# A change to a kernel

A Trainium2 kernel in Tile for eight cores. Each change is traced through the code before it is run; then its result is given, and at the end why.

## The inputs

From the reference program:

~~~python
kernel_name = 'mk_macaron_d1_jaxref_r4_be4fd2'
~~~

The reference program's inputs, by name, type and shape, before any split over the cores:

~~~text
L0_attn_x: bfloat16 [2, 4096, 256]
L0_attn_Wq: bfloat16 [256, 256]
L0_attn_Wk: bfloat16 [256, 256]
L0_attn_Wv: bfloat16 [256, 256]
L0_attn_Wb: bfloat16 [256, 4]
L0_attn_conv_q_w: bfloat16 [256, 1, 4]
L0_attn_conv_k_w: bfloat16 [256, 1, 4]
L0_attn_conv_v_w: bfloat16 [256, 1, 4]
L0_attn_rms_w: bfloat16 [64]
L0_attn_Wo: bfloat16 [256, 256]
L0_ffn_gate_w: bfloat16 [256, 8]
L0_ffn_w1: bfloat16 [8, 256, 128]
L0_ffn_w2: bfloat16 [8, 128, 256]
L0_ffn_w3: bfloat16 [8, 256, 128]
~~~

## The kernel

This version passes the check below.

~~~python
import contextlib
import itertools
import numpy as np
import ml_dtypes
import concourse.bass as bass
import concourse.tile as tile
from concourse import mybir
ACT = mybir.ActivationFunctionType
OP = mybir.AluOpType
AX = mybir.AxisListType
BF = mybir.dt.bfloat16
F32 = mybir.dt.float32
GROUPS = [list(range(8))]
EPS = 1e-5
LEV = (2, 4, 8, 16, 32, 64)
def input_shard_spec():
    return {"L0_attn_x": (None, ("core_a", "core_b", "hbm"), None)}
def _consts():
    p = np.arange(128)[:, None]
    c = np.arange(128)[None, :]
    cols = {}
    parts = []
    off = 0
    def add(name, arr):
        nonlocal off
        cols[name] = (off, arr.shape[1])
        parts.append(arr.astype(np.float32))
        off += arr.shape[1]
    add("ident", (p == c))
    add("negident", -(p == c).astype(np.float32))
    add("upper", (p <= c))
    bd = ((p // 64) == (c // 64))
    add("bd", bd)
    add("negbd", -bd.astype(np.float32))
    c64 = np.arange(64)[None, :]
    for b in (1,) + LEV:
        blk, e = c64 // b, c64 % b
        col = blk * 2 * b + e
        add("lev%d" % b, ((p // b % 2 == 1) & (p // (2 * b) == col // (2 * b))).astype(np.float32))
    add("ind", ((p // 64) == np.arange(2)[None, :]))
    add("up1", (p == 2 * c64))
    return cols, np.concatenate(parts, axis=1).astype(ml_dtypes.bfloat16)
def even(ap, b):
    return ap.rearrange("p u (n two b) -> p u n two b", two=2, b=b)[:, :, :, 0, :]
def odd(ap, b):
    return ap.rearrange("p u (n two b) -> p u n two b", two=2, b=b)[:, :, :, 1, :]
def ev1(ap, b):
    return ap.rearrange("p (n two b) -> p n two b", two=2, b=b)[:, :, 0, :]
def od1(ap, b):
    return ap.rearrange("p (n two b) -> p n two b", two=2, b=b)[:, :, 1, :]
def merge(*streams):
    live = list(streams)
    while live:
        live = [it for it in live if next(it, live) is not live]
def kernel(tc, ins, outs):
    with contextlib.ExitStack() as st:
        _kernel(tc, ins, outs[0], st)
def _kernel(tc, ins, out, st):
    nc = tc.nc
    cols, carr = _consts()
    cdram = nc.inline_tensor(carr, name="consts_tab")
    pdram = nc.inline_tensor((np.arange(8) > 0).astype(np.float32).reshape(8, 1), name="core_tab")
    zdram = nc.inline_tensor(np.zeros((1, 2048), ml_dtypes.bfloat16), name="zero_tab")
    const = st.enter_context(tc.tile_pool(name="const", bufs=1))
    big = st.enter_context(tc.tile_pool(name="big", bufs=1))
    wk = st.enter_context(tc.tile_pool(name="wk", bufs=2))
    wk3 = st.enter_context(tc.tile_pool(name="wk3", bufs=3))
    ps = st.enter_context(tc.tile_pool(name="ps", bufs=3, space=bass.MemoryType.PSUM))
    psy = st.enter_context(tc.tile_pool(name="psy", bufs=1, space=bass.MemoryType.PSUM))
    dram = st.enter_context(tc.tile_pool(name="dram", bufs=1, space=bass.MemoryType.DRAM))
    att = st.enter_context(tc.tile_pool(name="att", bufs=1))
    cur = [0]
    def T(pool, shape, dt, name, **kw):
        return pool.tile(shape, dt, name="%s_%d" % (name, cur[0]), **kw)
    def psf(shape, dt=F32):
        return ps.tile(shape, dt, tag="f%d" % cur[0], name="mmf")
    def psw(shape, dt=F32):
        return psy.tile(shape, dt, tag="y%d" % cur[0], name="mmy")
    x_sb = big.tile([128, 8, 256], BF, name="x_sb")
    xv = ins["L0_attn_x"].rearrange("b (i p) d -> p b i d", p=128)
    C = const.tile([128, carr.shape[1]], BF, name="C")
    gate = const.tile([128, 2, 8], BF, name="gate")
    w1 = const.tile([128, 2, 8, 128], BF, name="w1")
    w3 = const.tile([128, 2, 8, 128], BF, name="w3")
    w2 = const.tile([128, 8, 256], BF, name="w2")
    wqkv = const.tile([128, 2, 3, 256], BF, name="wqkv")
    wb = const.tile([128, 2, 4], BF, name="wb")
    wo = const.tile([128, 2, 256], BF, name="wo")
    cw = const.tile([128, 6, 4], BF, name="cw")
    rw = const.tile([128, 1], BF, name="rw")
    prmt = const.tile([128, 1], F32, name="prmt")
    nc.sync.dma_start(out=x_sb[:, 2:4, :], in_=xv[:, 0, 2:4])
    nc.scalar.dma_start(out=x_sb[:, 0:2, :], in_=xv[:, 0, 0:2])
    nc.sync.dma_start(out=C[:], in_=cdram[:, :])
    nc.scalar.dma_start(out=gate[:], in_=ins["L0_ffn_gate_w"].rearrange("(k p) e -> p k e", p=128))
    for k in range(2):
        nc.scalar.dma_start(out=w1[:, k], in_=ins["L0_ffn_w1"][:, k * 128:(k + 1) * 128, :].rearrange("e p h -> p e h"))
        nc.sync.dma_start(out=w3[:, k], in_=ins["L0_ffn_w3"][:, k * 128:(k + 1) * 128, :].rearrange("e p h -> p e h"))
    nc.sync.dma_start(out=x_sb[:, 4:8, :], in_=xv[:, 1])
    nc.sync.dma_start(out=w2[:], in_=ins["L0_ffn_w2"].rearrange("e h d -> h e d"))
    for n, nm in enumerate(("q", "k", "v")):
        nc.sync.dma_start(out=cw[:, 2 * n:2 * n + 2, :], in_=ins["L0_attn_conv_%s_w" % nm].rearrange("(k p) o t -> p k (o t)", p=128))
    for n, nm in enumerate(("Wq", "Wk", "Wv")):
        nc.sync.dma_start(out=wqkv[:, :, n, :], in_=ins["L0_attn_" + nm].rearrange("(k p) n -> p k n", p=128))
    nc.sync.dma_start(out=wb[:], in_=ins["L0_attn_Wb"].rearrange("(k p) n -> p k n", p=128))
    nc.sync.dma_start(out=wo[:], in_=ins["L0_attn_Wo"].rearrange("(k p) n -> p k n", p=128))
    rv = ins["L0_attn_rms_w"].rearrange("(p o) -> p o", o=1)
    nc.sync.dma_start(out=rw[0:64], in_=rv)
    nc.sync.dma_start(out=rw[64:128], in_=rv)
    pid = nc.gpsimd.partition_id()
    nc.gpsimd.dma_start(out=prmt[:], in_=pdram[bass.ds(pid, 1), :].to_broadcast([128, 1]))
    vpid = nc.vector.partition_id()
    def cst(name):
        o, n = cols[name]
        return C[:, o:o + n]
    ident = cst("ident")
    identf = const.tile([128, 128], F32, name="identf")
    nhalf = const.tile([128, 16], F32, name="nhalf")
    nc.gpsimd.memset(nhalf[:], -0.5)
    gatef = const.tile([128, 2, 8], F32, name="gatef")
    warm = const.tile([128, 1], F32, name="warm")
    nc.vector.memset(warm[:], 0.0)
    nc.scalar.activation(out=warm[:], in_=warm[:], func=ACT.Silu)
    nc.gpsimd.tensor_copy(out=identf[:], in_=ident)
    nc.gpsimd.tensor_copy(out=gatef[:], in_=gate[:])
    diag = const.tile([128, 6, 4, 128], BF, name="diag")
    wos = const.tile([128, 2, 256], BF, name="wos")
    cwf = const.tile([128, 6, 4], F32, name="cwf")
    rwf = const.tile([128, 1], F32, name="rwf")
    nc.gpsimd.tensor_copy(out=cwf[:], in_=cw[:])
    nc.gpsimd.tensor_copy(out=rwf[:], in_=rw[:])
    for j in (2, 3, 4, 5, 0, 1):
        for t in range(4):
            nc.gpsimd.tensor_scalar(out=diag[:, j, t, :], in0=ident, scalar1=cwf[:, j, t:t + 1], scalar2=None, op0=OP.mult)
    nc.gpsimd.tensor_scalar(out=wos[:], in0=wo[:], scalar1=rwf[:], scalar2=None, op0=OP.mult)
    def rsq(ap):
        sh = list(ap.shape)
        y = T(wk, sh, F32, "rsy")
        t = T(wk, sh, F32, "rst")
        nc.vector.tensor_scalar(out=y[:].bitcast(mybir.dt.int32), in0=ap.bitcast(mybir.dt.int32), scalar1=-0.5, scalar2=float(0x5F3759DF), op0=OP.mult, op1=OP.add)
        for n in range(2):
            nc.vector.scalar_tensor_tensor(out=t[:], in0=ap, scalar=-0.5, in1=y[:], op0=OP.mult, op1=OP.mult)
            nc.vector.tensor_tensor(out=t[:], in0=t[:], in1=y[:], op=OP.mult)
            nc.vector.scalar_tensor_tensor(out=ap if n == 1 else y[:], in0=t[:], scalar=1.5, in1=y[:], op0=OP.add, op1=OP.mult)
    x1 = big.tile([128, 8, 256], F32, name="x1")
    ssqe = big.tile([128, 8, 4], F32, name="ssqe")
    xnT = att.tile([128, 2, 1024], BF, name="xnT")
    kT = att.tile([128, 2, 1024], BF, name="kT")
    qT = att.tile([128, 2, 1024], BF, name="qT")
    qbd = att.tile([128, 2, 2, 512], BF, name="qbd")
    kbd = att.tile([128, 4, 2, 2, 128], BF, name="kbd")
    ATa = att.tile([128, 8, 4, 128], BF, name="ATa")
    Ta = att.tile([128, 8, 4, 128], BF, name="Ta")
    Ua = att.tile([128, 8, 4, 128], BF, name="Ua")
    ktok = att.tile([128, 8, 256], BF, name="ktok")
    kvb = att.tile([128, 8, 2, 256], BF, name="kvb")
    cbv = att.tile([128, 8, 2, 4], F32, name="cbv")
    sall = att.tile([128, 15, 256], BF, name="sall")
    sbd = att.tile([128, 7, 2, 2, 128], BF, name="sbd")
    ybuf = [[att.tile([128, 8, 128], BF, name="ybuf%d_%d" % (m, n)) for n in range(2)] for m in range(2)]
    def zero(ap, n):
        src = zdram[0:1, 0:n].to_broadcast([128, n])
        nc.sync.dma_start(out=ap, in_=src.rearrange("p (a c) -> p a c", a=ap.shape[1]) if len(ap.shape) == 3 else src)
    zero(kbd[:].rearrange("p i a b c -> p (i a b c)"), 2048)
    zero(qbd[:].rearrange("p a b c -> p (a b c)"), 2048)
    for t in (Ta, Ua):
        for b in range(2):
            nc.sync.dma_start(out=t[:, 4 * b:4 * b + 4].rearrange("p t h c -> p (t h) c"), in_=cdram[:, 0:128].unsqueeze(1).to_broadcast([128, 16, 128]))
    for t in ybuf[0] + ybuf[1]:
        nc.sync.dma_start(out=t[:], in_=cdram[:, 0:128].unsqueeze(1).to_broadcast([128, 8, 128]))
    zero(sall[:, 0:7].rearrange("p a b -> p (a b)"), 1792)
    for w in range(2):
        zero(sbd[:, :, w].rearrange("p a c d -> p a (c d)"), 1792)
    def stats(src, t0, nt):
        mv = T(wk, [128, nt, 2], F32, "mv")
        for i in range(nt):
            bst = T(wk3, [128, 6], F32, "bst")
            nc.vector.bn_stats(out=bst[:], in_=src[:, t0 + i, :])
            nc.vector.bn_aggr(out=mv[:, i, :], in_=bst[:])
        rstd = T(wk, [128, nt], F32, "rstd")
        nc.vector.tensor_scalar(out=rstd[:], in0=mv[:, :, 1], scalar1=EPS, scalar2=None, op0=OP.add)
        rsq(rstd[:])
        return mv, rstd
    def norm_T(src, i, mv, rstd, j, dst, sl):
        xn = T(wk3, [128, 256], BF, "xn")
        nc.vector.tensor_scalar(out=xn[:], in0=src[:, i, :], scalar1=mv[:, j, 0:1], scalar2=rstd[:, j:j + 1], op0=OP.subtract, op1=OP.mult)
        pt = psf([128, 2, 128], BF)
        for k in range(2):
            nc.tensor.transpose(pt[:, k, :], xn[:, k * 128:(k + 1) * 128], ident)
        nc.scalar.copy(out=dst[:, :, sl], in_=pt[:])
    def norm_Tf(src, i, mv, rstd, j, dst, sl):
        xf = att.tile([128, 256], F32, name="xf", bufs=2)
        nc.vector.tensor_scalar(out=xf[:], in0=src[:, i, :], scalar1=mv[:, j, 0:1], scalar2=rstd[:, j:j + 1], op0=OP.subtract, op1=OP.mult)
        pt = psf([128, 2, 128], F32)
        for k in range(2):
            nc.tensor.transpose(pt[:, k, :], xf[:, k * 128:(k + 1) * 128], identf[:])
        xTf = att.tile([128, 2, 128], F32, name="xTf", bufs=2)
        nc.scalar.copy(out=xTf[:], in_=pt[:])
        nc.scalar.copy(out=dst[:, :, sl], in_=pt[:])
        return xTf
    def gating(src, t0, nt, exact):
        n = nt * 128
        xT = T(wk, [128, 2, n], BF, "xT")
        mv, rstd = stats(src, t0, nt)
        lg = psf([128, nt, 8])
        for i in range(nt):
            sl = slice(i * 128, i * 128 + 128)
            if exact:
                xx, gw, cl = norm_Tf(src, t0 + i, mv, rstd, i, xT, sl), gatef, slice(0, 128)
            else:
                norm_T(src, t0 + i, mv, rstd, i, xT, sl)
                xx, gw, cl = xT, gate, sl
            for k in range(2):
                nc.tensor.matmul(lg[:, i, :], xx[:, k, cl], gw[:, k, :], start=(k == 0), stop=(k == 1))
        mx = T(wk, [128, nt, 8], F32, "mx")
        for i in range(nt):
            nc.vector.max(out=mx[:, i, :], in_=lg[:, i, :])
        sh = [128, nt, 8]
        d = T(wk, sh, F32, "d")
        nc.vector.tensor_tensor(out=d[:], in0=lg[:], in1=mx[:, :, 0:1].to_broadcast(sh), op=OP.subtract)
        th = T(wk, sh, F32, "th")
        nc.scalar.activation(out=th[:], in_=d[:], func=ACT.Tanh, scale=0.5)
        sel = T(wk, sh, F32, "sel")
        nc.vector.tensor_tensor(out=sel[:], in0=lg[:], in1=mx[:, :, 1:2].to_broadcast(sh), op=OP.is_ge)
        den = T(wk, sh, F32, "den")
        nc.vector.tensor_scalar(out=den[:], in0=th[:], scalar1=-1.0, scalar2=1.0, op0=OP.mult, op1=OP.add)
        ex = T(wk, sh, F32, "ex")
        nc.vector.reciprocal(out=den[:], in_=den[:])
        nc.vector.scalar_tensor_tensor(out=ex[:], in0=th[:], scalar=1.0, in1=den[:], op0=OP.add, op1=OP.mult)
        z = T(wk, [128, nt], F32, "z")
        nc.vector.tensor_reduce(out=z[:], in_=ex[:], axis=AX.X, op=OP.add)
        nc.vector.reciprocal(out=z[:], in_=z[:])
        nc.vector.tensor_tensor(out=sel[:], in0=ex[:], in1=sel[:], op=OP.mult)
        s = T(wk3, sh, BF, "s")
        last = nc.vector.tensor_tensor(out=s[:], in0=sel[:], in1=z[:].unsqueeze(2).to_broadcast(sh), op=OP.mult)
        return xT, s, last
    def experts(src, t0, nt, dst, xTw, sw, off=0, hooks={}):
        n = nt * 128
        xT, s = xTw[:, :, off * 128:off * 128 + n], sw[:, off:off + nt]
        ny = (nt + 1) // 2
        yb = [psw([128, 2, 256]) for _ in range(ny)]
        xsl, hl = {}, {}
        pack = nt <= 2
        def s1(e):
            sb = psf([128, n])
            for i in range(nt):
                nc.tensor.matmul(sb[:, i * 128:(i + 1) * 128], s[:, i, e:e + 1].to_broadcast([128, 128]), ident, start=True, stop=True)
            sbs = T(wk, [128, 1, n], BF, "sbs")
            nc.scalar.copy(out=sbs[:, 0, :], in_=sb[:])
            xs = T(wk, [128, 2, n], BF, "xs")
            nc.vector.tensor_tensor(out=xs[:], in0=xT, in1=sbs[:].to_broadcast([128, 2, n]), op=OP.mult)
            xsl[e] = xs
        def s2(e):
            xs = xsl.pop(e)
            if pack:
                hp = psf([128, 2, n])
                h1, h3 = hp[:, 0, :], hp[:, 1, :]
            else:
                h1, h3 = psf([128, n])[:], psf([128, n])[:]
            for w, hh in ((w1, h1), (w3, h3)):
                for k in range(2):
                    nc.tensor.matmul(hh, w[:, k, e, :], xs[:, k, :], start=(k == 0 and not (pack and w is w3)), stop=(k == 1), skip_group_check=True)
            a = T(wk, [128, n], BF, "a")
            nc.scalar.activation(out=a[:], in_=h1, func=ACT.Silu)
            h = T(wk, [128, n], BF, "h")
            nc.vector.tensor_tensor(out=h[:], in0=h3, in1=a[:], op=OP.mult)
            hl[e] = h
        def s3(e):
            h = hl.pop(e)
            for i in range(nt):
                nc.tensor.matmul(yb[i // 2][:, i % 2, :], h[:, i * 128:(i + 1) * 128], w2[:, e, :],
                                 start=(e == 0 and i % 2 == 0), stop=(e == 7), skip_group_check=True)
        s1(0)
        for e in range(9):
            if e + 1 < 8:
                s1(e + 1)
            if e < 8:
                s2(e)
            if e >= 1:
                s3(e - 1)
            if e in hooks:
                hooks[e]()
        for j in range(ny):
            m = min(2, nt - 2 * j)
            nc.vector.scalar_tensor_tensor(out=dst[:, t0 + 2 * j:t0 + 2 * j + m, :], in0=yb[j][:, 0:m, :], scalar=0.5,
                                           in1=src[:, t0 + 2 * j:t0 + 2 * j + m, :], op0=OP.mult, op1=OP.add)
    us = {}
    hmine = [big.tile([128, 6, 3], BF, name="hmine%d" % b) for b in range(2)]
    hall = [big.tile([128, 8, 18], BF, name="hall%d" % b) for b in range(2)]
    def lnT(t0):
        mv, rstd = stats(x1, t0, 2)
        for i in (1, 0):
            norm_T(x1, t0 + i, mv, rstd, i, xnT, slice((t0 + i) * 128, (t0 + i + 1) * 128))
    def halo(b):
        p = psf([128, 6, 3])
        e = (4 * b + 4) * 128
        for j in range(6):
            for k in range(2):
                nc.tensor.matmul(p[:, j, :], wqkv[:, k, j // 2, (j % 2) * 128:(j % 2) * 128 + 128], xnT[:, k, e - 3:e], start=(k == 0), stop=(k == 1))
        nc.vector.tensor_copy(out=hmine[b][:], in_=p[:])
        with tc.collective(replica_groups=GROUPS, shared_outs=[hall[b][:]], sems=1, stream="s%d" % b) as cc:
            (recv,) = cc.sems
            inc = cc.remote_dma_broadcast_einops(hall[b][:], hmine[b][:].rearrange("p a b -> p (a b)"), remote_sem=recv, repeat="R p f -> S p R f")
            cc.wait_inc(recv, inc, acquire=[hall[b][:]])
    def proj(b, j):
        if b not in us:
            us[b] = T(att, [128, 6, 515], BF, "u")
        p = psf([128, 512])
        for k in range(2):
            nc.tensor.matmul(p[:], wqkv[:, k, j // 2, (j % 2) * 128:(j % 2) * 128 + 128], xnT[:, k, 512 * b:512 * b + 512], start=(k == 0), stop=(k == 1))
        nc.scalar.copy(out=us[b][:, j, 3:515], in_=p[:])
    def halo_in(b):
        nc.vector.tensor_scalar(out=us[b][:, :, 0:3].unsqueeze(1), in0=hall[b][:, bass.ds((vpid + 7) % 8, 1), :].rearrange("p o (a b) -> p o a b", a=6),
                                scalar1=prmt[:, 0:1], scalar2=None, op0=OP.mult)
    def conv(b, j, dst):
        p = psf([128, 512])
        for t in range(4):
            nc.tensor.matmul(p[:], diag[:, j, t, :], us[b][:, j, t:t + 512], start=(t == 0), stop=(t == 3))
        nc.scalar.activation(out=dst, in_=p[:], func=ACT.Silu)
    vTs = {}
    def pmask(name, u):
        return cst(name).bitcast(mybir.dt.int16).rearrange("p (n b) -> p n b", b=1).unsqueeze(1).to_broadcast([128, u, 64, 1])
    def kv1(b):
        cs = slice(512 * b, 512 * b + 512)
        sq = T(att, [128, 2, 512], BF, "sq")
        for j in (2, 3):
            proj(b, j)
        halo_in(b)
        for j in (2, 3):
            conv(b, j, kT[:, j - 2, cs])
        nc.vector.tensor_tensor(out=sq[:], in0=kT[:, :, cs], in1=kT[:, :, cs], op=OP.mult)
        pss = psf([128, 4, 8])
        for i in range(4):
            for k in range(2):
                nc.tensor.matmul(pss[:, i, 4:8], xnT[:, k, (4 * b + i) * 128:(4 * b + i + 1) * 128], wb[:, k, :], start=(k == 0), stop=(k == 1))
            for c in range(2):
                nc.tensor.matmul(pss[:, i, 2 * c:2 * c + 2], sq[:, c, i * 128:(i + 1) * 128], cst("ind"), start=True, stop=True)
        bt = T(wk, [128, 4, 4], F32, "bt")
        nc.scalar.activation(out=bt[:], in_=pss[:, :, 4:8], func=ACT.Tanh, scale=0.5)
        rk = T(wk, [128, 4, 4], F32, "rk")
        nc.vector.tensor_copy(out=rk[:], in_=pss[:, :, 0:4])
        nc.vector.tensor_scalar(out=bt[:], in0=bt[:], scalar1=0.5, scalar2=0.5, op0=OP.mult, op1=OP.add)
        ri = T(wk, [128, 4, 4], F32, "ri")
        nc.vector.reciprocal(out=ri[:], in_=rk[:])
        nc.vector.tensor_tensor(out=cbv[:, 4 * b:4 * b + 4, 0, :], in0=bt[:], in1=ri[:], op=OP.mult)
        vTs[b] = bt, rk
    def kv2(b):
        tl = range(4 * b, 4 * b + 4)
        for i in tl:
            pt = psf([128, 256], BF)
            for k in range(2):
                nc.tensor.transpose(pt[:, k * 128:(k + 1) * 128], kT[:, k, i * 128:(i + 1) * 128], ident)
            nc.scalar.copy(out=ktok[:, i, :], in_=pt[:])
            nc.vector.tensor_tensor(out=kvb[:, i, 0].rearrange("p (h d) -> p h d", h=4), in0=pt[:].rearrange("p (h d) -> p h d", h=4),
                                    in1=cbv[:, i, 0].unsqueeze(2).to_broadcast([128, 4, 64]), op=OP.mult)
        for i in tl:
            pk = psw([128, 2, 128], BF)
            for k in range(2):
                nc.tensor.transpose(pk[:, k, :], kvb[:, i, 0, k * 128:(k + 1) * 128], ident)
            nc.scalar.mul(out=kbd[0:64, i % 4, :, 0, :], in_=pk[0:64], mul=-1.0)
            nc.vector.tensor_scalar(out=kbd[64:128, i % 4, :, 1, :], in0=pk[64:128], scalar1=-1.0, scalar2=None, op0=OP.mult)
        for i in tl:
            pa = psf([128, 4, 128])
            for pr in range(2):
                nc.tensor.matmul(pa[:, 2 * pr:2 * pr + 2, :], kT[:, pr, i * 128:(i + 1) * 128], kbd[:, i % 4, pr], start=True, stop=True)
            nc.scalar.copy(out=ATa[:, i], in_=pa[:])
            nc.vector.copy_predicated(out=odd(Ua[:, i], 1), mask=pmask("up1", 4), data=pa[:].rearrange("p u (n two b) -> p u n two b", two=2, b=1)[:, :, :, 1, :])
        for i in (4 * b, 4 * b + 2):
            pa = psf([128, 2, 4, 64])
            for n in range(2):
                for hh in range(4):
                    nc.tensor.matmul(pa[:, n, hh, :], kbd[:, i % 4 + n, hh // 2, hh % 2, :], ev1(kT[:, hh // 2, (i + n) * 128:(i + n + 1) * 128], 1), start=True, stop=True)
            nc.vector.copy_predicated(out=even(Ta[:, i:i + 2].rearrange("p t h c -> p (t h) c"), 1), mask=pmask("lev1", 8), data=pa[:].rearrange("p t h (n b) -> p (t h) n b", b=1))
    def vtok(b):
        for j in (4, 5):
            proj(b, j)
            yield
        vT = att.tile([128, 2, 512], BF, name="vT")
        for j in (4, 5):
            conv(b, j, vT[:, j - 4, :])
            yield
        bt, rk = vTs[b]
        nc.gpsimd.tensor_tensor(out=rk[:], in0=rk[:], in1=nhalf[:].rearrange("p (a b) -> p a b", a=4), op=OP.pow)
        nc.gpsimd.tensor_tensor(out=cbv[:, 4 * b:4 * b + 4, 1, :], in0=bt[:], in1=rk[:], op=OP.mult)
        for i in range(4):
            pt = psf([128, 256], BF)
            for k in range(2):
                nc.tensor.transpose(pt[:, k * 128:(k + 1) * 128], vT[:, k, i * 128:(i + 1) * 128], ident)
            nc.vector.tensor_tensor(out=kvb[:, 4 * b + i, 1].rearrange("p (h d) -> p h d", h=4), in0=pt[:].rearrange("p (h d) -> p h d", h=4),
                                    in1=cbv[:, 4 * b + i, 1].unsqueeze(2).to_broadcast([128, 4, 64]), op=OP.mult)
            yield
    AQs = {}
    def qpath(b):
        cs = slice(512 * b, 512 * b + 512)
        sq = T(att, [128, 2, 512], BF, "sq")
        for j in (0, 1):
            proj(b, j)
            yield
            conv(b, j, qT[:, j, cs])
            yield
        for h in range(2):
            nc.gpsimd.tensor_copy(out=qbd[64 * h:64 * h + 64, :, h, :], in_=qT[64 * h:64 * h + 64, :, cs])
        nc.gpsimd.tensor_tensor(out=sq[:], in0=qT[:, :, cs], in1=qT[:, :, cs], op=OP.mult)
        AQs[b] = AQ = T(att, [128, 4, 4, 128], BF, "AQ")
        for i in range(4):
            pb = psf([128, 4, 128])
            for pr in range(2):
                nc.tensor.matmul(pb[:, 2 * pr:2 * pr + 2, :], kT[:, pr, (4 * b + i) * 128:(4 * b + i + 1) * 128], qbd[:, pr, :, i * 128:(i + 1) * 128], start=True, stop=True)
            nc.vector.tensor_tensor(out=AQ[:, i], in0=pb[:], in1=cst("upper").unsqueeze(1).to_broadcast([128, 4, 128]), op=OP.mult)
            yield
        psq = psf([128, 4, 4])
        for i in range(4):
            for c in range(2):
                nc.tensor.matmul(psq[:, i, 2 * c:2 * c + 2], sq[:, c, i * 128:(i + 1) * 128], cst("ind"), start=True, stop=True)
        nc.vector.tensor_scalar(out=ssqe[:, 4 * b:4 * b + 4, :], in0=psq[:], scalar1=64.0 * EPS, scalar2=None, op0=OP.mult)
    def levels(pi):
        tl = [(t, h) for t in (2 * pi, 2 * pi + 1) for h in range(4)]
        Tp = Ta[:, 2 * pi:2 * pi + 2].rearrange("p t h c -> p (t h) c")
        Up = Ua[:, 2 * pi:2 * pi + 2].rearrange("p t h c -> p (t h) c")
        for lv, b in enumerate(LEV):
            nb = 64 // b
            y = ybuf[lv % 2][pi % 2]
            py = psf([128, 8, 64])
            for n, (t, h) in enumerate(tl):
                nc.tensor.matmul(py[:, n, :], ATa[:, t, h, :], ev1(Ta[:, t, h, :], b), start=True, stop=True)
            nc.vector.copy_predicated(out=even(y[:], b), mask=cst("lev%d" % b).bitcast(mybir.dt.int16).rearrange("p (n b) -> p n b", b=b).unsqueeze(1).to_broadcast([128, 8, nb, b]),
                                      data=py[:].rearrange("p u (n b) -> p u n b", b=b))
            yield
            if b < 64:
                pT = psf([128, 8, 64])
                for n, (t, h) in enumerate(tl):
                    nc.tensor.matmul(pT[:, n, :], Ua[:, t, h, :], ev1(y[:, n, :], b), start=True, stop=True)
                nc.scalar.copy(out=even(Tp, b), in_=pT[:].rearrange("p u (n b) -> p u n b", b=b))
            pU = psw([128, 8, 64])
            for n, (t, h) in enumerate(tl):
                nc.tensor.matmul(pU[:, n, :], y[:, n, :], od1(Ua[:, t, h, :], b), start=True, stop=True)
            if b < 64:
                nc.scalar.copy(out=odd(Up, b), in_=pU[:].rearrange("p u (n b) -> p u n b", b=b))
            else:
                nc.scalar.copy(out=Up[0:64, :, 64:128], in_=pU[0:64])
            nc.gpsimd.tensor_copy(out=y[:], in_=ident.unsqueeze(1).to_broadcast([128, 8, 128]))
            yield
    WUs, MTs, Xs = {}, {}, {}
    def wu(pi):
        W = T(att, [128, 2, 2, 256], BF, "WU", bufs=2)
        for n in range(2):
            t = 2 * pi + n
            WUs[t] = W[:, n]
            pw = psf([128, 4, 128])
            for h in range(4):
                nc.tensor.matmul(pw[:, h, :], Ua[:, t, h, :], kvb[:, t, :, h * 64:(h + 1) * 64], start=True, stop=True)
            nc.scalar.copy(out=W[:, n].rearrange("p w (h d) -> p h w d", h=4), in_=pw[:].rearrange("p h (w d) -> p h w d", w=2))
        pm = psf([128, 4, 128])
        nc.tensor.matmul(pm[:], ident, cst("negident").unsqueeze(1).to_broadcast([128, 4, 128]), start=True, stop=False, skip_group_check=True)
        for n in range(4):
            t, pr = 2 * pi + n // 2, n % 2
            nc.tensor.matmul(pm[:, n, :], W[:, n // 2, 0, pr * 128:(pr + 1) * 128], ktok[:, t, pr * 128:(pr + 1) * 128], start=False, stop=True, skip_group_check=True)
        MT = T(att, [128, 4, 128], BF, "MT", bufs=2)
        MTs[2 * pi], MTs[2 * pi + 1] = MT[:, 0:2], MT[:, 2:4]
        nc.vector.tensor_tensor(out=MT[:], in0=pm[:], in1=cst("negbd").unsqueeze(1).to_broadcast([128, 4, 128]), op=OP.mult)
    X0 = att.tile([128, 2, 256], BF, name="X0")
    nc.gpsimd.memset(X0[:], 0.0)
    for pr in range(2):
        nc.gpsimd.tensor_copy(out=X0[:, pr, 0:128], in_=ident)
    def chain(t):
        Xo = X0 if t % 4 == 0 else Xs[t]
        Xs[t] = Xo
        px = psw([128, 2, 256])
        Xn = T(att, [128, 2, 256], BF, "Xc", bufs=4)
        for pr in range(2):
            nc.tensor.matmul(px[:, pr, :], MTs[t][:, pr, :], Xo[:, pr, :], start=True, stop=False, skip_group_check=True)
            nc.tensor.matmul(px[:, pr, 128:256], ktok[:, t, pr * 128:(pr + 1) * 128], WUs[t][:, 1, pr * 128:(pr + 1) * 128], start=False, stop=True, skip_group_check=True)
        nc.scalar.copy(out=Xn[:, :, 0:128], in_=px[:, :, 0:128])
        nc.vector.tensor_tensor(out=Xn[:, :, 128:256], in0=px[:, :, 128:256], in1=cst("bd").unsqueeze(1).to_broadcast([128, 2, 128]), op=OP.mult)
        Xs[t + 1] = Xn
    def local(pi):
        b = pi // 2
        AQ = AQs[b][:, 2 * (pi % 2):2 * (pi % 2) + 2]
        pq = psw([128, 2, 2, 128])
        for n in range(2):
            for hh in range(4):
                h = hh % 2
                nc.tensor.matmul(pq[64 * h:64 * h + 64, n, hh // 2, :], WUs[2 * pi + n][:, 0, hh * 64:(hh + 1) * 64], AQ[:, n, hh, :], start=True, stop=True)
        Q = T(att, [128, 2, 2, 128], BF, "QeT")
        nc.vector.tensor_tensor(out=Q[:], in0=qT[:, :, 256 * pi:256 * pi + 256].rearrange("p a (t c) -> p t a c", t=2), in1=pq[:], op=OP.subtract)
        pp = psf([128, 2, 2, 128])
        for n in range(2):
            for pr in range(2):
                nc.tensor.matmul(pp[:, n, pr, :], Xc[2 * pi + n][:, pr, 0:128], Q[:, n, pr, :], start=True, stop=True)
        nc.scalar.copy(out=qT[:, :, 256 * pi:256 * pi + 256].rearrange("p a (t c) -> p t a c", t=2), in_=pp[:])
        po = psf([128, 2, 256])
        for n in range(2):
            t = 2 * pi + n
            for pr in range(2):
                nc.tensor.matmul(po[:, n, pr * 128:(pr + 1) * 128], Q[:, n, pr, :], Xc[t][:, pr, 128:256], start=True, stop=False, skip_group_check=True)
                for h in range(2):
                    hh = 2 * pr + h
                    nc.tensor.matmul(po[:, n, hh * 64:(hh + 1) * 64], AQ[:, n, hh, :], WUs[t][:, 1, hh * 64:(hh + 1) * 64], start=False, stop=True, skip_group_check=True)
        nc.scalar.copy(out=kvb[:, 2 * pi:2 * pi + 2, 0, :], in_=po[:])
    Xc = {}
    def chains(b):
        for pi in (2 * b, 2 * b + 1):
            wu(pi)
            for t in (2 * pi, 2 * pi + 1):
                chain(t)
                Xc[t] = Xs[t]
    smine = [big.tile([128, 2, 2, 64], BF, name="smine%d" % b) for b in range(2)]
    def exchange(b, during=None):
        Xl = Xs.pop(4 * b + 4)
        sm = smine[b]
        for h in range(2):
            hs = slice(64 * h, 64 * h + 64)
            nc.vector.tensor_copy(out=sm[hs, 1], in_=Xl[hs, :, 128 + 64 * h:192 + 64 * h])
        ptp = psf([128, 2, 128], BF)
        for pr in range(2):
            nc.tensor.transpose(ptp[:, pr, :], Xl[:, pr, 0:128], ident)
        for h in range(2):
            hs = slice(64 * h, 64 * h + 64)
            nc.scalar.copy(out=sm[hs, 0], in_=ptp[hs, :, 64 * h:64 * h + 64])
        with tc.collective(replica_groups=GROUPS, shared_outs=[sall[:, 7:15]], sems=1, stream="s%d" % b) as cc:
            (recv,) = cc.sems
            inc = cc.remote_dma_broadcast_einops(sall[:, 7:15], sm[:].rearrange("p w a b -> p (w a b)"), remote_sem=recv, repeat="R p f -> S p R f")
            if during:
                during()
            cc.wait_inc(recv, inc, acquire=[sall[:, 7:15]])
    def combine(b):
        for h in range(2):
            hs = slice(64 * h, 64 * h + 64)
            nc.vector.tensor_copy(out=sbd[hs, :, :, :, 64 * h:64 * h + 64], in_=sall[hs, bass.ds(vpid, 7), :].rearrange("p j (w a b) -> p j w a b", w=2, a=2))
        S = sbd[:, 0, 1]
        for j in range(1, 7):
            pz = psf([128, 2, 128])
            for pr in range(2):
                nc.tensor.matmul(pz[:, pr, :], sbd[:, j, 0, pr, :], S[:, pr, :], start=True, stop=True)
            Sn = T(wk, [128, 2, 128], BF, "Sn", bufs=3)
            nc.vector.tensor_tensor(out=Sn[:], in0=pz[:], in1=sbd[:, j, 1], op=OP.add)
            S = Sn
        return S
    def fin(t0, nt, S0):
        pcs = []
        ms = T(wk, [128, nt, 4], F32, "ms")
        for i in range(0, nt, 2):
            m = min(2, nt - i)
            pc = (psf if i == 0 else psw)([128, m, 256])
            for a in range(m):
                nc.tensor.matmul(pc[:, a, :], ident, kvb[:, t0 + i + a, 0, :], start=True, stop=False, skip_group_check=True)
                for pr in range(2):
                    nc.tensor.matmul(pc[:, a, pr * 128:(pr + 1) * 128], qT[:, pr, (t0 + i + a) * 128:(t0 + i + a + 1) * 128], S0[:, pr, :], start=False, stop=True, skip_group_check=True)
            osq = att.tile([128, 2, 256], F32, name="osq")
            nc.scalar.activation(out=osq[:, 0:m], in_=pc[:], func=ACT.Square)
            nc.vector.tensor_reduce(out=ms[:, i:i + m, :].rearrange("p t h -> p (t h)"), in_=osq[:, 0:m].rearrange("p t (h d) -> p (t h) d", h=4), axis=AX.X, op=OP.add)
            pcs.append(pc)
        nc.vector.scalar_tensor_tensor(out=ms[:], in0=ms[:], scalar=1.0 / 64, in1=ssqe[:, t0:t0 + nt, :], op0=OP.mult, op1=OP.add)
        rsq(ms[:])
        for i in range(nt):
            t = t0 + i
            on = T(att, [128, 256], BF, "on", bufs=2)
            nc.vector.tensor_tensor(out=on[:].rearrange("p (h d) -> p h d", h=4), in0=pcs[i // 2][:, i % 2, :].rearrange("p (h d) -> p h d", h=4),
                                    in1=ms[:, i, :].unsqueeze(2).to_broadcast([128, 4, 64]), op=OP.mult)
            pt2 = psf([128, 2, 128], BF)
            for k in range(2):
                nc.tensor.transpose(pt2[:, k, :], on[:, k * 128:(k + 1) * 128], ident)
            oT = T(att, [128, 2, 128], BF, "oT", bufs=2)
            nc.scalar.copy(out=oT[:], in_=pt2[:])
            pwo = psf([128, 256])
            for k in range(2):
                nc.tensor.matmul(pwo[:], oT[:, k, :], wos[:, k, :], start=(k == 0), stop=(k == 1))
            nc.vector.tensor_tensor(out=x1[:, t, :], in0=pwo[:], in1=x1[:, t, :], op=OP.add)
    def send(t0, nt):
        b, i0 = t0 // 4, t0 % 4
        oall = {(0, 0): ATa, (0, 2): kvb, (1, 0): Ta, (1, 2): Ua}[b, i0][:].rearrange("p r h c -> p r (h c)")
        src, pat = x_sb[:, t0:t0 + nt].rearrange("p i d -> p (i d)"), "R p f -> S p R f"
        with tc.collective(replica_groups=GROUPS, shared_outs=[oall], sems=1, stream="s%d" % b) as cc:
            (recv,) = cc.sems
            inc = cc.remote_dma_broadcast_einops(oall, src, remote_sem=recv, repeat=pat)
            cc.wait_inc(recv, inc, acquire=[oall])
        ov = out[b].rearrange("(r i p) d -> r i p d", r=8, p=128)
        for i in range(nt):
            nc.sync.dma_start(out=ov[:, i0 + i].rearrange("r p d -> p r d"), in_=oall[:, :, i * 256:(i + 1) * 256])
    Ss, gs = {}, {}
    def ffn1(b):
        cur[0] = b
        t0 = 4 * b
        if b == 0:
            g1 = gating(x_sb, t0 + 2, 2, True)
            g0 = gating(x_sb, t0, 2, True)
            off = 0
        else:
            g0 = g1 = gating(x_sb, t0, 4, True)
            off = 2
        experts(x_sb, t0 + 2, 2, x1, *g1[:2], off)
        experts(x_sb, t0, 2, x1, *g0[:2], 0, {2: lambda: lnT(t0 + 2), 5: lambda: halo(b)})
        return g1
    def kv(b):
        cur[0] = b
        lnT(4 * b)
        kv1(b)
        kv2(b)
    def invert(b):
        cur[0] = b
        merge(levels(2 * b), levels(2 * b + 1), itertools.chain(vtok(b), qpath(b)))
    def states(b):
        cur[0] = b
        chains(b)
        exchange(b, lambda: [local(pi) for pi in (2 * b, 2 * b + 1)])
    def join(b):
        cur[0] = b
        Ss[b] = combine(b)
    def finish(b):
        cur[0] = b
        fin(4 * b, 4, Ss[b])
        gs[b] = gating(x1, 4 * b, 4, False)
    def ffn2(b):
        cur[0] = b
        for p in (0, 2):
            experts(x1, 4 * b + p, 2, x_sb, *gs[b][:2], p)
            send(4 * b + p, 2)
    first = ffn1(0)
    kv(0)
    with tc.issue_after(first[2].ins):
        ffn1(1)
    invert(0)
    kv(1)
    states(0)
    join(0)
    invert(1)
    finish(0)
    states(1)
    join(1)
    finish(1)
    ffn2(0)
    ffn2(1)
~~~

## The check

Each version is built for the chip and then run in the instruction-level simulator with its race detector on. The run must end, and the outputs must be finite and agree with the reference within bounds. A version can fail by a data race, a semaphore race, a deadlock, NaN or inf, wrong values, a read of memory that it has not written, or a refusal by the build. The simulator fills memory that was never written with NaN and refuses most reads of bytes that still belong to an earlier tile. Tile gives a tile its slot at its first write; tiles of one tag take their slots in the order in which the code first writes them, while other ready work may be reordered; a deadlock over slots is found when the kernel is built.

## Change 1, to the kernel above

~~~diff
--- before.py
+++ after.py
@@ -147,8 +147,6 @@
     xnT = att.tile([128, 2, 1024], BF, name="xnT")
     kT = att.tile([128, 2, 1024], BF, name="kT")
     qT = att.tile([128, 2, 1024], BF, name="qT")
-    qbd = att.tile([128, 2, 2, 512], BF, name="qbd")
-    kbd = att.tile([128, 4, 2, 2, 128], BF, name="kbd")
     ATa = att.tile([128, 8, 4, 128], BF, name="ATa")
     Ta = att.tile([128, 8, 4, 128], BF, name="Ta")
     Ua = att.tile([128, 8, 4, 128], BF, name="Ua")
@@ -161,8 +159,6 @@
     def zero(ap, n):
         src = zdram[0:1, 0:n].to_broadcast([128, n])
         nc.sync.dma_start(out=ap, in_=src.rearrange("p (a c) -> p a c", a=ap.shape[1]) if len(ap.shape) == 3 else src)
-    zero(kbd[:].rearrange("p i a b c -> p (i a b c)"), 2048)
-    zero(qbd[:].rearrange("p a b c -> p (a b c)"), 2048)
     for t in (Ta, Ua):
         for b in range(2):
             nc.sync.dma_start(out=t[:, 4 * b:4 * b + 4].rearrange("p t h c -> p (t h) c"), in_=cdram[:, 0:128].unsqueeze(1).to_broadcast([128, 16, 128]))
@@ -234,7 +230,7 @@
         s = T(wk3, sh, BF, "s")
         last = nc.vector.tensor_tensor(out=s[:], in0=sel[:], in1=z[:].unsqueeze(2).to_broadcast(sh), op=OP.mult)
         return xT, s, last
-    def experts(src, t0, nt, dst, xTw, sw, off=0, hooks={}):
+    def experts(src, t0, nt, dst, xTw, sw, off=0, hooks={}, alone=False):
         n = nt * 128
         xT, s = xTw[:, :, off * 128:off * 128 + n], sw[:, off:off + nt]
         ny = (nt + 1) // 2
@@ -242,7 +238,7 @@
         xsl, hl = {}, {}
         pack = nt <= 2
         def s1(e):
-            sb = psf([128, n])
+            sb = ps.tile([128, n], F32, tag="f0", name="mmf") if alone else psf([128, n])
             for i in range(nt):
                 nc.tensor.matmul(sb[:, i * 128:(i + 1) * 128], s[:, i, e:e + 1].to_broadcast([128, 128]), ident, start=True, stop=True)
             sbs = T(wk, [128, 1, n], BF, "sbs")
@@ -353,23 +349,25 @@
             nc.scalar.copy(out=ktok[:, i, :], in_=pt[:])
             nc.vector.tensor_tensor(out=kvb[:, i, 0].rearrange("p (h d) -> p h d", h=4), in0=pt[:].rearrange("p (h d) -> p h d", h=4),
                                     in1=cbv[:, i, 0].unsqueeze(2).to_broadcast([128, 4, 64]), op=OP.mult)
+        kb = T(att, [128, 4, 2, 128], BF, "kb")
         for i in tl:
             pk = psw([128, 2, 128], BF)
             for k in range(2):
                 nc.tensor.transpose(pk[:, k, :], kvb[:, i, 0, k * 128:(k + 1) * 128], ident)
-            nc.scalar.mul(out=kbd[0:64, i % 4, :, 0, :], in_=pk[0:64], mul=-1.0)
-            nc.vector.tensor_scalar(out=kbd[64:128, i % 4, :, 1, :], in0=pk[64:128], scalar1=-1.0, scalar2=None, op0=OP.mult)
+            nc.scalar.mul(out=kb[:, i % 4], in_=pk[:], mul=-1.0)
         for i in tl:
             pa = psf([128, 4, 128])
-            for pr in range(2):
-                nc.tensor.matmul(pa[:, 2 * pr:2 * pr + 2, :], kT[:, pr, i * 128:(i + 1) * 128], kbd[:, i % 4, pr], start=True, stop=True)
+            for hh in range(4):
+                hs = slice(64 * (hh % 2), 64 * (hh % 2) + 64)
+                nc.tensor.matmul(pa[:, hh, :], kT[hs, hh // 2, i * 128:(i + 1) * 128], kb[hs, i % 4, hh // 2, :], start=True, stop=True)
             nc.scalar.copy(out=ATa[:, i], in_=pa[:])
             nc.vector.copy_predicated(out=odd(Ua[:, i], 1), mask=pmask("up1", 4), data=pa[:].rearrange("p u (n two b) -> p u n two b", two=2, b=1)[:, :, :, 1, :])
         for i in (4 * b, 4 * b + 2):
             pa = psf([128, 2, 4, 64])
             for n in range(2):
                 for hh in range(4):
-                    nc.tensor.matmul(pa[:, n, hh, :], kbd[:, i % 4 + n, hh // 2, hh % 2, :], ev1(kT[:, hh // 2, (i + n) * 128:(i + n + 1) * 128], 1), start=True, stop=True)
+                    hs = slice(64 * (hh % 2), 64 * (hh % 2) + 64)
+                    nc.tensor.matmul(pa[:, n, hh, :], kb[hs, i % 4 + n, hh // 2, :], ev1(kT[hs, hh // 2, (i + n) * 128:(i + n + 1) * 128], 1), start=True, stop=True)
             nc.vector.copy_predicated(out=even(Ta[:, i:i + 2].rearrange("p t h c -> p (t h) c"), 1), mask=pmask("lev1", 8), data=pa[:].rearrange("p t h (n b) -> p (t h) n b", b=1))
     def vtok(b):
         for j in (4, 5):
@@ -398,14 +396,13 @@
             yield
             conv(b, j, qT[:, j, cs])
             yield
-        for h in range(2):
-            nc.gpsimd.tensor_copy(out=qbd[64 * h:64 * h + 64, :, h, :], in_=qT[64 * h:64 * h + 64, :, cs])
         nc.gpsimd.tensor_tensor(out=sq[:], in0=qT[:, :, cs], in1=qT[:, :, cs], op=OP.mult)
         AQs[b] = AQ = T(att, [128, 4, 4, 128], BF, "AQ")
         for i in range(4):
             pb = psf([128, 4, 128])
-            for pr in range(2):
-                nc.tensor.matmul(pb[:, 2 * pr:2 * pr + 2, :], kT[:, pr, (4 * b + i) * 128:(4 * b + i + 1) * 128], qbd[:, pr, :, i * 128:(i + 1) * 128], start=True, stop=True)
+            for hh in range(4):
+                hs, ts = slice(64 * (hh % 2), 64 * (hh % 2) + 64), slice((4 * b + i) * 128, (4 * b + i + 1) * 128)
+                nc.tensor.matmul(pb[:, hh, :], kT[hs, hh // 2, ts], qT[hs, hh // 2, ts], start=True, stop=True)
             nc.vector.tensor_tensor(out=AQ[:, i], in0=pb[:], in1=cst("upper").unsqueeze(1).to_broadcast([128, 4, 128]), op=OP.mult)
             yield
         psq = psf([128, 4, 4])
@@ -568,15 +565,21 @@
             nc.vector.tensor_tensor(out=x1[:, t, :], in0=pwo[:], in1=x1[:, t, :], op=OP.add)
     def send(t0, nt):
         b, i0 = t0 // 4, t0 % 4
-        oall = {(0, 0): ATa, (0, 2): kvb, (1, 0): Ta, (1, 2): Ua}[b, i0][:].rearrange("p r h c -> p r (h c)")
+        buf = {(0, 0): ATa, (0, 2): kvb, (1, 0): Ta, (1, 2): Ua}[b, i0 // 2 * 2]
+        flat = buf[:].rearrange("p r h c -> p (r h c)") if len(buf.shape) == 4 else buf
+        lo = 2048 * (i0 % 2)
+        oall = flat[:, lo:lo + 2048 * nt].rearrange("p (r f) -> p r f", r=8)
         src, pat = x_sb[:, t0:t0 + nt].rearrange("p i d -> p (i d)"), "R p f -> S p R f"
         with tc.collective(replica_groups=GROUPS, shared_outs=[oall], sems=1, stream="s%d" % b) as cc:
             (recv,) = cc.sems
             inc = cc.remote_dma_broadcast_einops(oall, src, remote_sem=recv, repeat=pat)
             cc.wait_inc(recv, inc, acquire=[oall])
         ov = out[b].rearrange("(r i p) d -> r i p d", r=8, p=128)
-        for i in range(nt):
-            nc.sync.dma_start(out=ov[:, i0 + i].rearrange("r p d -> p r d"), in_=oall[:, :, i * 256:(i + 1) * 256])
+        if nt == 1:
+            nc.sync.dma_start(out=ov[:, i0].rearrange("r p d -> p r d"), in_=oall)
+        else:
+            for i in range(nt):
+                nc.sync.dma_start(out=ov[:, i0 + i].rearrange("r p d -> p r d"), in_=oall[:, :, i * 256:(i + 1) * 256])
     Ss, gs = {}, {}
     def ffn1(b):
         cur[0] = b
@@ -606,15 +609,20 @@
     def join(b):
         cur[0] = b
         Ss[b] = combine(b)
-    def finish(b):
+    def finish(b, nt):
         cur[0] = b
-        fin(4 * b, 4, Ss[b])
-        gs[b] = gating(x1, 4 * b, 4, False)
-    def ffn2(b):
+        for t in range(4 * b, 4 * b + 4, nt):
+            fin(t, nt, Ss[b])
+            g = gating(x1, t, nt, False)
+            for i in range(nt):
+                gs[t + i] = g[:2] + (i,)
+    def ffn2(b, sizes):
         cur[0] = b
-        for p in (0, 2):
-            experts(x1, 4 * b + p, 2, x_sb, *gs[b][:2], p)
-            send(4 * b + p, 2)
+        t = 4 * b
+        for n in sizes:
+            experts(x1, t, n, x_sb, *gs[t], alone=b == 1)
+            send(t, n)
+            t += n
     first = ffn1(0)
     kv(0)
     with tc.issue_after(first[2].ins):
@@ -624,9 +632,9 @@
     states(0)
     join(0)
     invert(1)
-    finish(0)
+    finish(0, 4)
     states(1)
     join(1)
-    finish(1)
-    ffn2(0)
-    ffn2(1)
+    finish(1, 2)
+    ffn2(0, (2, 2))
+    ffn2(1, (2, 1, 1))
~~~

### Trace

**Step 1. The diff, hunk by hunk.**
- Tiles `qbd` and `kbd` (4096 bytes per partition each) leave `att`, and so do their two `zero(...)` DMAs.
- `experts` gains `alone`; when it is set, `s1` takes its PSUM tile from tag `f0` instead of `f1`.
- `kv2` gains `kb` [128, 4, 2, 128], tag per `cur`. One `scalar.mul` over 128 partitions replaces two 64-partition writes.
- In `kv2`, the `ATa` and `lev1` products contract over 64 partitions, `hs`, one matmul per head.
- In `qpath`, the two gpsimd copies into `qbd` go, and `pb` is made by four 64-partition matmuls.
- `send` picks its buffer by `i0 // 2 * 2` and a half by `lo`, with a one-DMA branch for `nt == 1`.
- `finish(b, nt)` loops; `gs` is keyed by tile index. `ffn2(b, sizes)` walks sizes, with `alone=b == 1`.
- Calls: `finish(0, 4)`, `finish(1, 2)`, `ffn2(0, (2, 2))`, `ffn2(1, (2, 1, 1))`.

**Step 2. Are any removed names still read?** `kbd` was read in `kv2` only and `qbd` in `qpath` only, and all those lines are replaced. SBUF: 8192 bytes leave, and `kb_0` and `kb_1` add 2048 each. `fin` and `gating` reuse tags at smaller shapes. No space question remains.

**Step 3. Is `kb` fully written before it is read?** `nc.scalar.mul(out=kb[:, i % 4], in_=pk[:], mul=-1.0)` runs for `i % 4` = 0, 1, 2, 3, each covering [128, 2, 128]. `pk` is [128, 2, 128] bf16, and both `k` halves are written by transposes. ScalarE may read bf16 from PSUM and the output is SBUF. All 4 × 2 × 128 columns are written before the second loop. Closed by that line.

**Step 4. Are the values the same?** Formerly head 0 of a pair used `kbd[0:64, .., 0, :]` with zeros below, and head 1 used `kbd[64:128, .., 1, :]` with zeros above. For hh = 0, `hs` is 0:64; for hh = 1, 64:128; for hh = 3, 64:128 with pair 1. Contracting only `hs` drops the zero terms. In the `lev1` product, `kb[hs, i % 4 + n, hh // 2, :]` is stationary with 128 columns, and `ev1(kT[hs, ...], 1)` gives 64 columns. In `qpath`, `kT[hs, hh // 2, ts]` against `qT[hs, hh // 2, ts]` is the same head product. Stationary and moving operands both start at 0 or both at 64, which the row-group rule permits. The arithmetic agrees.

**Step 5. Where do these matmuls write?** `pa = psf([128, 4, 128])` in fp32 is 4 × 128 × 4 = 2048 bytes, exactly one bank. For the first tile of b = 0, i = 0:
- hh = 0: partitions 0:64 of the operands, row tile 0, writes `pa[:, 0, :]`, bytes 0 to 511.
- hh = 1: partitions 64:128, row tile 64, writes `pa[:, 1, :]`, bytes 512 to 1023.
- hh = 2: row tile 0, bytes 1024 to 1535.
- hh = 3: row tile 64, bytes 1536 to 2047.

All four reach output partitions 0 to 127, so all four quadrants of one bank. Question: does anything keep hh = 0 and hh = 1 apart in time?

No instruction stands between them and no other engine touches `pa` until the `scalar.copy`. Both are on the TensorE queue, so Tile adds queue order only. The Trainium skill's TensorE page says matmuls on distinct row groups run concurrently in the array, starting about 4 ns apart. Each of these streams 128 columns, which lasts far longer, so the two overlap while both write the bank. The in-order end of matmuls does not separate their writes in time.

The Trainium skill's PSUM page says different row tiles cannot access one PSUM bank at the same time, that software must synchronise them, and that two such writes into one bank × quadrant raise `PSUM_COLLISION` at four or more fp32 columns per matmul. Here there are 128 columns. Disjoint columns are no defence, since the collision is by bank and quadrant. Tile's bank tracking likewise excludes exactly this pair. The suspicion stands: an unordered PSUM bank conflict.

**Step 6. Did the earlier code have such pairs?** The `kbd` and `qbd` forms contracted over all 128 partitions with zeros filled in, so every matmul occupied all row groups. `local` writes `pq[64 * h:64 * h + 64, ...]`, but those are column tiles with full contraction, and different column tiles may share a bank on disjoint partitions. The row tiling is new here.

**Step 7. Other sites of the same kind.** `pa = psf([128, 2, 4, 64])` is 2 × 4 × 64 × 4 = 2048 bytes, one bank; its eight matmuls alternate rows 0 and 64. `pb` in `qpath` is one bank too, with hh alternating in the same way for i = 0, 1, 2, 3. All three repeat the conflict, for both values of b.

**Step 8. `start=True` on each matmul.** Each clears the bits of the whole bank, but no matmul here accumulates onto an earlier one, so serial values would be right.

**Step 9. `finish` and `gs`.** With b = 1, nt = 2: t = 4 sets `gs[4]` offset 0 and `gs[5]` offset 1; t = 6 sets `gs[6]` and `gs[7]`. `ffn2(1)` reads `gs[4]`, `gs[6]`, `gs[7]`; the last slices `xT` at 128:256 and `s` at 1:2. With b = 0, `gs[2]` has offset 2, as before. Slots: `s_1` has three tiles in three slots. `xT_1` has three in two slots, and the first belongs to the finished `ffn1(1)`. No cycle appears.

**Step 10. `experts` with nt = 1.** `hp` is [128, 2, 128]; `w1` starts the bank and the first `w3` matmul overwrites clear bits. `yb` uses `[:, 0:1, :]` with m = 1. Tag `f0` is requested by `ffn2(1)` after every request of `ffn2(0)`, so the slots come in code order.

**Step 11. `send`.** (b, i0) = (1, 2): `Ua`, columns 0:2048. (1, 3): 3 // 2 * 2 = 2, `Ua`, columns 2048:4096, seen as [128, 8, 256]. `src` is [128, 256]. For i0 = 0 or 2 with nt = 2, the view is [128, 8, 512] as before. The halves are disjoint, and the output index `ov[:, i0]` is right.

**Step 12. Weighing.** Indexing, values, slots and sends hold up. The one fault is in Steps 5 and 7: neighbouring matmuls on row tiles 0 and 64 write one bank with nothing between them. It is met first in `kv2(0)`, at `pa[:, 0, :]` and `pa[:, 1, :]`, before any wrong output could be compared. The remaining doubt is whether the checker models row tiles within TensorE; if it does not, the values would agree. The forecast is a data race in the form of a PSUM bank conflict.

Verdict before the run: it fails with a data race (chance of passing: 24 in 100).

### Result

The version failed with a data race.

~~~text
concourse.bass_interp.WorkerRaceCondition: Worker process crashed during simulation: 1 (exit code 1), 2 (exit code 1), 3 (exit code 1), 5 (exit code 1), 6 (exit code 1), 7 (exit code 1), 8 (exit code 1)
Worker 1 raised bass_rust.PsumBankConflict: PSUM bank conflict (core 0): PE WRITE(mmf_809) and the earlier PE WRITE(mmf_809) both use PSUM bank 0, partitions 0-31, and nothing orders them: the earlier instruction is PE instruction #590 and engine PE is only synchronized with PE instructions through #584. PSUM collision: two Tensor Engine matmuls from different row tiles (stationary operands at SBUF partitions 0 and 64, tiling mode 64x128) write the same PSUM bank quadrant (partitions 0-127 and 0-127) without ordering. The PE array runs different row tiles of one tiling mode concurrently; on tr [cut]
Prior Instruction I-810 :  PE Matmult out=[dt.float32@mmf_809_set:[[512, 128], [1, 128]]] in=[dt.bfloat16@kb_0_792_set:[[1024, 64], [1, 128]], dt.bfloat16@kT_197_set:[[2048, 64], [1, 128]]] start_tensor_calc=True stop_tensor_calc=True tile_size=(64, 128) tile_position=(0, 0) ldweights=False  layer=timed_kernel
Current Instruction I-811 :  PE Matmult out=[dt.float32@mmf_809_set+128:[[512, 128], [1, 128]]] in=[dt.bfloat16@kb_0_792_set+65536:[[1024, 64], [1, 128]], dt.bfloat16@kT_197_set+131072:[[2048, 64], [1, 128]]] start_tensor_calc=True stop_tensor_calc=True tile_size=(64, 128) tile_position=(64, 0) ldweights=False  layer=timed_kernel
Prior Instruction Traceback:
File "kernel.py", line 57, in kernel
_kernel(tc, ins, outs[0], st)
File "kernel.py", line 627, in _kernel
kv(0)
File "kernel.py", line 601, in kv
kv2(b)
File "kernel.py", line 362, in kv2
nc.tensor.matmul(pa[:, hh, :], kT[hs, hh // 2, i * 12
~~~

## Trying a fix

Step 5 found this fault: I-810 at `tile_position=(0, 0)` and I-811 at `tile_position=(64, 0)` both write `mmf_809`, bank 0, unordered. Step 7's two other sites share it. Each row tile needs its own PSUM tile; full contraction would undo the change.

~~~diff
--- before.py
+++ after.py
@@ -357,17 +357,19 @@
             nc.scalar.mul(out=kb[:, i % 4], in_=pk[:], mul=-1.0)
         for i in tl:
-            pa = psf([128, 4, 128])
-            for hh in range(4):
-                hs = slice(64 * (hh % 2), 64 * (hh % 2) + 64)
-                nc.tensor.matmul(pa[:, hh, :], kT[hs, hh // 2, i * 128:(i + 1) * 128], kb[hs, i % 4, hh // 2, :], start=True, stop=True)
-            nc.scalar.copy(out=ATa[:, i], in_=pa[:])
-            nc.vector.copy_predicated(out=odd(Ua[:, i], 1), mask=pmask("up1", 4), data=pa[:].rearrange("p u (n two b) -> p u n two b", two=2, b=1)[:, :, :, 1, :])
+            for h in range(2):
+                hs = slice(64 * h, 64 * h + 64)
+                pa = psf([128, 2, 128])
+                for pr in range(2):
+                    nc.tensor.matmul(pa[:, pr, :], kT[hs, pr, i * 128:(i + 1) * 128], kb[hs, i % 4, pr, :], start=True, stop=True)
+                nc.scalar.copy(out=ATa[:, i].rearrange("p (a h) c -> p a h c", h=2)[:, :, h, :], in_=pa[:])
+                nc.vector.copy_predicated(out=odd(Ua[:, i].rearrange("p (a h) c -> p a h c", h=2)[:, :, h, :], 1), mask=pmask("up1", 2), data=pa[:].rearrange("p u (n two b) -> p u n two b", two=2, b=1)[:, :, :, 1, :])
         for i in (4 * b, 4 * b + 2):
-            pa = psf([128, 2, 4, 64])
-            for n in range(2):
-                for hh in range(4):
-                    hs = slice(64 * (hh % 2), 64 * (hh % 2) + 64)
-                    nc.tensor.matmul(pa[:, n, hh, :], kb[hs, i % 4 + n, hh // 2, :], ev1(kT[hs, hh // 2, (i + n) * 128:(i + n + 1) * 128], 1), start=True, stop=True)
-            nc.vector.copy_predicated(out=even(Ta[:, i:i + 2].rearrange("p t h c -> p (t h) c"), 1), mask=pmask("lev1", 8), data=pa[:].rearrange("p t h (n b) -> p (t h) n b", b=1))
+            for h in range(2):
+                hs = slice(64 * h, 64 * h + 64)
+                pa = psf([128, 4, 64])
+                for n in range(2):
+                    for pr in range(2):
+                        nc.tensor.matmul(pa[:, 2 * n + pr, :], kb[hs, i % 4 + n, pr, :], ev1(kT[hs, pr, (i + n) * 128:(i + n + 1) * 128], 1), start=True, stop=True)
+                nc.vector.copy_predicated(out=even(Ta[:, i:i + 2].rearrange("p t h c -> p (t h) c").rearrange("p (a h) c -> p a h c", h=2)[:, :, h, :], 1), mask=pmask("lev1", 4), data=pa[:].rearrange("p u (n b) -> p u n b", b=1))
     def vtok(b):
         for j in (4, 5):
@@ -400,9 +402,11 @@
         AQs[b] = AQ = T(att, [128, 4, 4, 128], BF, "AQ")
         for i in range(4):
-            pb = psf([128, 4, 128])
-            for hh in range(4):
-                hs, ts = slice(64 * (hh % 2), 64 * (hh % 2) + 64), slice((4 * b + i) * 128, (4 * b + i + 1) * 128)
-                nc.tensor.matmul(pb[:, hh, :], kT[hs, hh // 2, ts], qT[hs, hh // 2, ts], start=True, stop=True)
-            nc.vector.tensor_tensor(out=AQ[:, i], in0=pb[:], in1=cst("upper").unsqueeze(1).to_broadcast([128, 4, 128]), op=OP.mult)
+            ts = slice((4 * b + i) * 128, (4 * b + i + 1) * 128)
+            for h in range(2):
+                hs = slice(64 * h, 64 * h + 64)
+                pb = psf([128, 2, 128])
+                for pr in range(2):
+                    nc.tensor.matmul(pb[:, pr, :], kT[hs, pr, ts], qT[hs, pr, ts], start=True, stop=True)
+                nc.vector.tensor_tensor(out=AQ[:, i].rearrange("p (a h) c -> p a h c", h=2)[:, :, h, :], in0=pb[:], in1=cst("upper").unsqueeze(1).to_broadcast([128, 2, 128]), op=OP.mult)
             yield
         psq = psf([128, 4, 4])
~~~

Each PSUM tile now receives writes from one row tile only, and live tiles hold separate banks; a slot is reused only after its readers finish. The three slots per `f` tag suffice, since each tile is evacuated before its code asks for a third. The head order survives through the `(a h)` views. The remaining risks are a refused strided view in `copy_predicated` and a fault in the sends or the `alone` slots that the race hid; both seem modest. Chance of passing: 82 in 100.

The patched version passed the check.

The pass confirms that no row-tile conflict is reported at the three sites, and that the strided views, the half sends and the `alone` slots get through the check; the patched version was not run on a chip. The patch cures the fault. Its price is in instructions: each one that reads `pa` or `pb` becomes two, one per head parity, so the first `pa`, which had two readers, now has four reads. The changes at the three sites ran together, so none is proven alone. The printed code shows no other place to mend.

## Why change 1 failed

The rule that decides is on the Trainium skill's PSUM page: two TensorE writes from different row tiles of one tiling mode may not meet in one bank × quadrant, and software has to keep them apart. Tile adds only queue order there. Before the change, the zeros in `kbd` and `qbd` let each matmul contract over all 128 partitions, so no two row tiles existed.

The fault is real on a chip too: the page gives error 1004 as measured at four or more fp32 columns per matmul, and 128 or 64 are written here.

The trace in hindsight. The forecast was right, and Step 5 decided it; Steps 6 and 7 hold as well.

Recounted: 8192 bytes removed against 2 × 2048 added; `pa` at [128, 2, 4, 64] is 2048 bytes; `Ua` halves 0:2048 and 2048:4096; three `s_1` tiles for three slots.

The result settles Step 12's doubt whether the checker models row tiles inside TensorE. The first conflict stopped the run, so the failing run did not reach the further sites of Step 7. The patched version changes them too, and its pass agrees with Steps 8 to 11 on values, slots and sends.

To carry over. When a matmul is cut into matmuls over fewer partitions that fall on different row tiles, such as those starting at partitions 0 and 64, check that no two from different row tiles write the same PSUM bank and quadrant with only queue order between them, even in disjoint columns. Matmuls on the same row tile may share the bank.
